# A change to a kernel

A Trainium2 kernel in raw Bass. Each change is traced through the code before it is run; then its result is given, and at the end why.

## The kernel

This version passes the check below. Parts that the changes do not touch are left out, as marked.

~~~python
from contextlib import ExitStack
import concourse.bass as bass
from concourse import mybir
F32 = mybir.dt.float32
F32R = mybir.dt.float32r
BF16 = mybir.dt.bfloat16
I32 = mybir.dt.int32
U8 = mybir.dt.uint8
ALU = mybir.AluOpType
ACT = mybir.ActivationFunctionType
AX_X = mybir.AxisListType.X
P = 128
# ... lines 13 to 15 left out
def each(engine, first, end, body):
    if end - first == 1:
        body(first)
    elif end > first:
        with engine.Fori(first, end) as i:
            body(i)
# ... lines 22 to 29 left out
def gated_cross_attention_and_moe(
    nc, x, ctx, mask, g_xattn, g_ffn, Wq, bq, Wk, bk, Wv, bv, Wo, bo,
    gate_w, W1, b1, W2, b2, sW1, sb1, sW2, sb2, out,
):
    B, SQ, D = x.shape
    SK = ctx.shape[1]
    H = 16
    DH = D // H
    E, _, F = W1.shape
    NT = B * SQ // P
    TB = SQ // P
    C = D // P
    FC = F // P
    HC = H // C
    CTX = B * SK
    SCALE = float(DH) ** -0.5
    HK = H * SK
    CHUNKS, NPAIR = [], 0
    for j in range(0, HK, P):
        h0, h1 = j // SK, (min(j + P, HK) - 1) // SK + 1
        CHUNKS.append((h0, h1, NPAIR, min(P, HK - j)))
        NPAIR += h1 - h0
    NCH = len(CHUNKS)
    PARTS = ((0, 4), (4, 8), (8, NCH))
    FIRST = 3
    PAIRS = H // 2
# ... lines 56 to 62 stand in the diff
    NB = NT - NA
    NR = (TOP * NT * P + E * (P - 1)) // P
    TILES = NA + NR + NB
    R0, R1 = NA, NA + NR
    PH = E + 2
# ... lines 68 to 75 stand in the diff
    rows_v = rows.rearrange("(t p) d -> t p d", p=P)
    y_v = routed_y.rearrange("(t p) d -> t p d", p=P)
    chunked = lambda w: w.rearrange("(c p) n -> p c n", p=P)
    W1_v = W1.rearrange("e (c p) f -> e p c f", p=P)
    W2_v = W2.rearrange("e (c p) h -> e p c h", p=P)
    with ExitStack() as stack:
        def sb(name, shape, dt=F32, where=stack):
            return where.enter_context(nc.sbuf_tensor(name, shape, dt))
        def sem(name):
            return stack.enter_context(nc.semaphore(name))
# ... lines 86 to 93 left out
        stage2 = sb("stage2", [P, FC, D])
        ident = sb("ident", [P, P])
        ones = sb("ones", [P, P], BF16)
        before = sb("before", [P, P], BF16)
# ... lines 98 to 128 left out
        kstack = a("kstack", [P, GROUPED, C, CTX], F32R)
        kd = a("kd", [P, 2, GROUPED, C, 2, SK], F32R)
        kT = kd[:].rearrange("p n g c h k -> p (n g c h k)").rearrange("p (s c n) -> p s c n", s=2, c=C)
        qstack = a("qstack", [P, 2, GROUPED, C, P], F32R)
        vals = x2[0:SK].rearrange("k t d -> k (t d)")[:, NT * D - B * H * (DH + 1):].rearrange(
            "k (h b d) -> k h b d", b=B, d=DH + 1)
        spread_v = a("spread_v", [P, NPAIR, B, DH + 1])
        early = stage1[:].rearrange("p c f -> p (c f)")
# ... lines 137 to 145 stand in the diff
        rstd = a("rstd", [P, NT])
        nw = a("nw", [P, 3, NT])
        xn = a("xn", [P, 2, D])
# ... lines 149 to 151 left out
        prob = front[:, 0:H * SK].rearrange("p (h k) -> p h k", k=SK)
        probT = a("probT", [P, NCH, P])
# ... lines 154 to 189 left out
        half = sb("half", [P, 2, NT])
        ps = stack.enter_context(nc.psum_tensor("ps", [P, 8, 512], F32))
        HG = (6, 6, 4)
        p_s12 = ps[:, 0:2, 0:HG[0] * SK].rearrange("p n (h k) -> p n h k", k=SK)
        p_s3 = ps[:, 2, 0:HG[2] * SK].rearrange("p (h k) -> p h k", k=SK)
        H12 = HG[0] + HG[1]
        BANK_PAIRS = HG[0] // 2
        part_bank = (3, 4, 3)
        p_in = ps[:, 5, 0:D]
# ... lines 199 to 205 stand in the diff
        p_x = ps[:, 5, 0:D].rearrange("p (c q) -> p c q", q=P)
        p_place = ps[:, 7, 0:(NT + 1) * E].rearrange("p (t e) -> p t e", e=E)
# ... lines 208 to 214 stand in the diff
            stage1_in stage2_in b1_in b2_in w1h_in w2h_in split_w1 split_w2 w1_ready w2_ready
            xT_ps xT_hi xT_lo h_ps h_add h_act hT_ps hT_hi hT_lo y_ps y_mid y_sum y_done y_stored
            g_mid out_ready out_stored""".split()
        S = {n: sem(n) for n in names}
# ... lines 219 to 222 left out
        def qrow(t, part, c):
            return qT[:, bass.ds(t % 2, 1), part, c, :].rearrange("p o q -> p (o q)")
        def stacked(row, g):
# ... lines 226 to 231 stand in the diff
        def _(sp):
            sp.dma_start(ctx_r[:, 0:NCT - 1, :],
                         ctx_v[0:(NCT - 1) * P, :].rearrange("(t p) d -> p t d", p=P)).then_inc(S["ctx_in"], 16)
# ... lines 235 to 237 left out
            sp.dma_start(xres[:, 0:FIRST, :], x_v[:, 0:FIRST, :]).then_inc(S["x_in0"], 16)
# ... lines 239 to 243 left out
            def load_rows(i, parity, kind):
                if not isinstance(i, int) or i >= 2:
                    sp.wait_ge(S["xT_ps"], i - 1)
                if kind == "routed":
                    src = rows_v[bass.ds(i - R0, 1)].rearrange("o p d -> (o p) d")
                else:
                    src = x2[:, bass.ds(i if kind == "early" else i - NR, 1), :].rearrange("p o d -> p (o d)")
                sp.dma_start(xrow[:, parity, :], src).then_inc(xrow_in[parity], 16)
            def move_keys():
                sp.wait_ge(S["k_zero"], 1)
                sp.wait_ge(S["kT_sb"], 2 * C)
                for g in range(GROUPED):
                    sp.dma_start(stacked(0, g), keys_of(0, g)).then_inc(S["k_stacked"], 16)
                sp.wait_ge(S["kT_lo"], 2 * C)
                for g in range(GROUPED // 2):
                    sp.dma_start(stacked(1, g), keys_of(1, g)).then_inc(S["k_stacked"], 16)
            def move_queries(t, parity):
                sp.wait_ge(S["q_sb"], t + 1)
                met(sp)
                there = q_moved_to[bass.ds(t, 1)].rearrange("o p s c q -> (o p) s c q")
                sp.dma_start(there, qT[:, parity]).then_inc(S["q_moved"], 16)
                if not isinstance(t, int) or t >= 2:
                    sp.wait_ge(S["s_ps"], t - 1)
                sp.wait_ge(S["q_moved"], 16 * t + 16)
                for row, part in enumerate((0, 0, 1)):
                    sp.dma_start(qstack[row * ROWS:(row + 1) * ROWS, parity, :, :, :].bitcast(F32),
                                 there[:, part].rearrange("(g r) c q -> r g c q", r=ROWS)
# ... lines 271 to 276 left out
            sp.wait_ge(S["ones_set"], 1)
# ... lines 278 to 285 left out
            SHARE = -(-NR // NB)
            for n in range(NB):
# ... lines 288 to 290 left out
                part = rows_v[n * SHARE:min((n + 1) * SHARE, NR)]
                sp.dma_start(part.rearrange("t p d -> p t d"), zeros[:].unsqueeze(1).to_broadcast(
                    [P, part.shape[0], D])).then_inc(S["rows_zeroed"], 16)
# ... lines 294 to 303 left out
            each(sp, 0, NT // 2 - 1, store_pair)
# ... lines 305 to 311 left out
        def _(pool):
            def load_w1(p, src):
                pool.dma_start(stage1[:], src).then_inc(S["stage1_in"], 16)
            def load_w2(p, src):
                pool.dma_start(stage2[:], src).then_inc(S["stage2_in"], 16)
            sW1_v, sW2_v = chunked(sW1), chunked(sW2)
            pool.memset(ident[:], 0.0).then_inc(S["consts"], 1)
            pool.memset(ones[:], 1.0).then_inc(S["consts"], 1)
# ... lines 320 to 326 stand in the diff
            pool.affine_select(out=ident[:], in_=ident[:], compare_op=ALU.not_equal, fill=1.0, base=0,
                               pattern=[[-1, P]], channel_multiplier=1).then_inc(S["consts"], 1)
            pool.affine_select(out=before[:], in_=before[:], compare_op=ALU.is_gt, fill=0.0, base=0,
# ... lines 330 to 350 stand in the diff
            pool.dma_start(kstack[ONE:ONE + 1, :, :], mask.rearrange("b k -> (b k)").unsqueeze(0).unsqueeze(0).to_broadcast(
                [1, PAIRS, CTX])).then_inc(S["mask_in"], 16)
# ... lines 353 to 359 stand in the diff
                some = slice(half * (GROUPED // 2), (half + 1) * (GROUPED // 2))
                one = [P, PAIRS // 2, 2, SK]
                pool.tensor_tensor(
                    kd[:, b % 2, some, :, :, :].rearrange("p g c h k -> p (g c) h k"),
                    kstack[:, some, :, b * SK:(b + 1) * SK].bitcast(F32).rearrange("p g c k -> p (g c) k"
                                                                                 ).unsqueeze(2).to_broadcast(one),
                    headsel[:].unsqueeze(1).unsqueeze(3).to_broadcast(one), ALU.mult
                ).then_inc(S["kd_ready"], 1)
            def normal(t):
                pool.wait_ge(S["ln_newton"], 4 * (1 + (t >= FIRST) + (t >= NT // 2)))
                pool.wait_ge(S["xn_ready"], t)
                pool.wait_ge(S["xnT_ps"], t - 1)
                pool.tensor_scalar(xn[:, t % 2, :], xres[:, t, :], mv[:, t, 0:1], rstd[:, t:t + 1],
                                   ALU.subtract, ALU.mult).then_inc(S["xn_ready"], 1)
            def add_bo(t0, t1):
                pool.wait_ge(S["bo_scaled"], 1)
                pool.wait_ge(S["xn_ready"], t1)
                pool.tensor_tensor(xres[:, t0:t1, :], xres[:, t0:t1, :],
                                   bo_bc[:].unsqueeze(1).to_broadcast([P, t1 - t0, D]), ALU.add
                                   ).then_inc(S["bo_added"], t1 - t0)
            def normal_two(t):
# ... lines 381 to 384 left out
                pool.tensor_scalar(x2row[:], xres[:, t, :], mv2[:, 0:1], nw2[:, 3:4], ALU.subtract, ALU.mult
# ... lines 386 to 400 left out
            def load_quarter_2(s, src, q):
                pool.dma_start(quarter_2(stage2, q), quarter_2(src, q)).then_inc(S["stage2_in"], 16)
# ... lines 403 to 408 left out
            def split_quarter_2(p, q):
                pool.wait_ge(S["stage2_in"], 64 * p + 64)
                pool.wait_ge(S["w2h_in"], 64 * p + 64)
                pool.tensor_tensor(quarter_2(w2hl[:, p, :, D:2 * D], q), quarter_2(stage2, q),
# ... lines 413 to 422 left out
            def split_w2(p, s):
# ... lines 424 to 426 left out
                pool.tensor_tensor(both[:, :, D:2 * D], stage2[:], both[:, :, 0:D].bitcast(F32),
# ... lines 428 to 440 left out
                pool.sem_inc(S["w2_ready"], 1)
            shared_b = (sb1.partition_broadcast(P), sb2.partition_broadcast(P))
            expert_b = lambda e: (b1[bass.ds(e, 1), :].rearrange("o f -> (o f)").partition_broadcast(P),
# ... lines 444 to 496 stand in the diff
                    normal_two(t - 2)
                if 5 <= t + 4 < NT:
                    normal(t + 4)
                if 2 <= t // 2 + 2 < B:
                    key_diag(t // 2 + 2, t % 2)
                if 5 <= t + 4 < NT:
                    add_bo(t + 4, t + 5)
# ... lines 504 to 509 stand in the diff
                    load_quarter_2(0, sW2_v, t - 5)
                    split_quarter_1(0, t - 5)
                if t == 9:
                    pool.wait_ge(S["split_w1"], 4)
                    ready_1(0)
                    load_b1(1, expert_b(0)[0])
                    load_b2(1, expert_b(0)[1])
                if 9 <= t < 13:
                    load_quarter_1(1, first_w1, t - 9)
                    split_quarter_2(0, t - 9)
                if t == 13:
                    pool.wait_ge(S["split_w2"], 4)
                    ready_2(0)
                if 13 <= t < 15:
                    load_quarter_2(1, first_w2, t - 13)
            for t in range(NT + 2):
                step(t)
# ... lines 527 to 539 left out
            pool.iota(tile_i[:], pattern=[[1, TILES], [0, PH - 1]], base=0, channel_multiplier=0).then_inc(S["tiles_set"], 1)
# ... lines 541 to 580 left out
        def _(pe):
            mm = nc.tensor.matmul
            pe.wait_ge(S["consts"], 9)
            pe.wait_ge(S["zero_set"], 1)
            pe.wait_ge(S["ctx_in"], 32)
            for k in range(NCT):
                n = min(P, CTX - k * P)
                dst = ps[:, k, :]
# ... lines 589 to 594 left out
            for n in range(2):
                pe.wait_ge(S["ctxT_sb"], (-(-HALF // P), NCT)[n])
                for co in range(C):
                    for ci in range(C):
                        last = mm(ps[:, k_banks[C * n + co], 0:HALF], wk[:, ci, co * P:(co + 1) * P],
# ... lines 600 to 605 stand in the diff
                        last = mm(dst[:, (b % 2) * D:(b % 2 + 1) * D], ctxT[:, ci, b * SK:(b + 1) * SK], wv[:, ci, :],
# ... lines 607 to 612 stand in the diff
                                               ident[0:E, 0:E])
                last.then_inc(S["gT_ps"], 1)
            def turn_rows(i, parity):
# ... lines 616 to 625 left out
            def up(i, p, s):
                pe.wait_ge(S["w1_ready"], p + 1)
                pe.wait_ge(S["xT_lo"], i + 1)
                for n in range(2):
                    if not isinstance(i, int) or i >= 1:
                        pe.wait_ge(S["h_add"], 2 * i - 1 + n)
                    part = lambda w, c: w[:, bass.ds(s, 1), c, n * (F // 2):(n + 1) * (F // 2)].rearrange(
                        "p o f -> p (o f)")
                    for c in range(C):
                        mm(p_h[:, n, :], xTh[:, c, :], part(w1l, c), start=c == 0, stop=False)
                        mm(p_h[:, n, :], xTh[:, c, :], part(w1h, c), start=False, stop=False)
                        last = mm(p_h[:, n, :], xTl[:, c, :], part(w1h, c), start=False, stop=c == C - 1)
                    last.then_inc(S["h_ps"], 1)
            def down(i, p, s):
                pe.wait_ge(S["w2_ready"], p + 1)
                if not isinstance(i, int) or i >= 1:
                    pe.wait_ge(S["y_sum"], i)
                for c in range(FC):
                    if c % (FC // 2) == 0:
                        pe.wait_ge(S["hT_lo"], 2 * i + 1 + c // (FC // 2))
                    part = lambda n: w2hl[:, bass.ds(s, 1), c, 0:n].rearrange("p o f -> p (o f)")
                    mm(p_y, hTh[:, c, :], part(2 * D), start=c == 0, stop=False)
                    last = mm(p_y[:, 0:D], hTl[:, c, :], part(D), start=False, stop=c == FC - 1)
                last.then_inc(S["y_ps"], 1)
            def norm_in(t, parity, bank=p_wo):
                pe.wait_ge(S["xn_ready"], t + 1)
                for c in range(C):
                    last = nc.tensor.transpose(bank[:, c * P:(c + 1) * P], xn[:, parity, c * P:(c + 1) * P], ident[:])
                last.then_inc(S["xnT_ps"], 1)
            def queries(t):
                pe.wait_ge(S["xnT_sb"], t + 1)
                for co in range(C):
                    for ci in range(C):
                        last = mm(p_in[:, co * P:(co + 1) * P], wq[:, ci, co * P:(co + 1) * P], xnT[:, ci, :],
                                  start=ci == 0, stop=ci == C - 1)
                last.then_inc(S["q_ps"], 1)
            def scores(t, parity):
                if not isinstance(t, int) or t >= 1:
                    pe.wait_ge(S["p_sub"], t)
                pe.wait_ge(q_stacked[parity], 48 * (t // 2) + 48)
                b = t // TB
                pe.wait_ge(S["kd_ready"], 2 * b + 2)
                for j in range(PAIRS):
                    c, g = j // GROUPED, j % GROUPED
                    last = mm(ps[:, j // BANK_PAIRS, (j % BANK_PAIRS) * 2 * SK:(j % BANK_PAIRS + 1) * 2 * SK],
# ... lines 671 to 673 left out
                last.then_inc(S["s_ps"], 1)
            def turn_probs(t, g):
                if g == 0:
                    pe.wait_ge(S["p_exp"], t + 1)
                    if not isinstance(t, int) or t >= 1:
                        pe.wait_ge(S["pt_sb"], 3 * t)
                if g == 2:
                    pe.wait_ge(S["pt_sb"], 3 * t + 1)
# ... lines 682 to 686 left out
                last.then_inc(S["pt_ps"], 1)
            def attend(t, j0, j1):
# ... lines 689 to 693 left out
                g = [n for n, (a0, a1) in enumerate(PARTS) if a0 < j1 <= a1][0]
                pe.wait_ge(S["pt_sb"], 3 * t + g + 1)
                for j in range(j0, j1):
                    h0, h1, at, n = CHUNKS[j]
                    last = mm(p_o[:, h0:h1, :], probT[0:n, j, :],
                              spread_v[0:n, at:at + h1 - h0, bass.ds(t // TB, 1), :].rearrange("k n o d -> k (n o) d"),
                              start=False, stop=j == NCH - 1)
                if j1 == PARTS[g][1]:
                    last.then_inc(S["pv_part"], 1)
            def turn_heads(t):
                pe.wait_ge(S["o_norm"], t + 1)
                if not isinstance(t, int) or t >= 1:
# ... lines 706 to 709 left out
            def project(t):
                pe.wait_ge(S["oT_sb"], t + 1)
                for c in range(C):
                    last = mm(p_wo, oT[:, c, :], wo[:, c, :], start=c == 0, stop=c == C - 1)
# ... lines 714 to 719 left out
            def route_logits(t):
                pe.wait_ge(S["x2T_sb"], t + 1)
                for c in range(C):
                    last = mm(p_l, x2T[:, c, :], gateT[:, c, :], start=c == 0, stop=c == C - 1)
                last.then_inc(S["l_ps"], 1)
            def step(t, parity):
                known = isinstance(t, int)
                ok = lambda u: not known or 0 <= u < NT
                if ok(t - 3):
                    pe.wait_ge(S["q_sb"], t + 3 if ok(t + 2) else NT)
                    route_logits(t - 3)
                if known and t == 0:
                    pe.wait_ge(S["gate_w_in"], 16)
                    pe.wait_ge(S["q_sb"], 3)
# ... lines 734 to 740 left out
                if known and t == NT - 1:
# ... lines 742 to 746 left out
                if ok(t - 1):
                    pe.wait_ge(S["xnT_sb"], t + 4 if ok(t + 3) else NT)
                    turn_heads(t - 1)
                if ok(t - 2):
                    if ok(t - 3):
                        pe.wait_ge(S["l_sb"], t - 2)
                    if known and t == NT - 1:
                        pe.wait_ge(S["xT_lo"], 1)
# ... lines 755 to 764 stand in the diff
                        pe.wait_ge(S["x2T_sb"], t - 1)
                    if known and t == 0:
                        pe.wait_ge(S["gT_sb"], 1)
# ... lines 768 to 770 left out
                if ok(t):
                    attend(t, 4, 8)
                    attend(t, 8, NCH)
                if known and t == NT - 1:
# ... lines 775 to 779 left out
            values((0, 1))
            pe.wait_ge(S["q_sb"], 1)
            norm_in(1, 1, p_in)
# ... lines 783 to 797 stand in the diff
            for t in range(NT - 3, NT + 3):
                step(t, t % 2)
            def places():
                pe.wait_ge(S["chosen_set"], 1)
                mm(p_place, before[:], chosen[:], start=True, stop=False)
                for u in range(NT):
                    last = mm(p_place[:, u + 1:NT + 1, :], ones[:],
                              chosen[:, u:u + 1, :].to_broadcast([P, NT - u, E]), start=False, stop=u == NT - 1)
                last.then_inc(S["rank_ps"], 1)
            def phase_at(i):
                if isinstance(i, int) and i < R0:
                    return 0, 0
                if isinstance(i, int) and i >= R1:
# ... lines 811 to 813 left out
            def tile(i, parity, now=None, last=None, between=None):
                known = isinstance(i, int)
                turn_hidden(i - 1)
                if not known or i < TILES:
# ... lines 818 to 820 left out
                if not known or i < TILES - 1:
# ... lines 822 to 833 left out
        def _(act):
# ... lines 835 to 843 left out
            def keys_hi(m):
                act.wait_ge(S["kT_ps"], m + 1)
                n, co = m // C, m % C
                act.activation(kT[:, 0, co, n * CTX // 2:(n + 1) * CTX // 2], ps[:, k_banks[m], 0:CTX // 2],
                               ACT.Identity, bias=bkT[:, co:co + 1]).then_inc(S["kT_sb"], 1)
            def deviations(part, t0, t1):
                act.wait_ge(S["ln_mv"], t1)
                act.activation(lnv[:, t0:t1], mv[:, t0:t1, 1], ACT.Ln, bias=eps[:, 0:1]).then_inc(S["ln_log"], 1)
                act.wait_ge(S["ln_log"], part + 1)
                act.activation(rstd[:, t0:t1], lnv[:, t0:t1], ACT.Exp, scale=-0.5).then_inc(S["ln_rstd"], 1)
            def norm_in(t, bank=p_wo):
                act.wait_ge(S["xnT_ps"], t + 1)
                act.activation(xnT[:].rearrange("p c q -> p (c q)"), bank, ACT.Copy).then_inc(S["xnT_sb"], 1)
            def queries(t):
                act.wait_ge(S["q_ps"], t + 1)
                if not isinstance(t, int) or t >= 2:
                    act.wait_ge(S["q_moved"], 16 * (t - 1))
# ... lines 861 to 863 left out
                last.then_inc(S["q_hi"], 1)
            def exponent(t):
                act.wait_ge(S["p_sub"], t + 1)
                act.activation(front[:, 0:H * SK], front[:, 0:H * SK], ACT.Exp, scale=SCALE).then_inc(S["p_exp"], 1)
            def turned_probs(t, g):
                act.wait_ge(S["pt_ps"], 3 * t + g + 1)
                if not isinstance(t, int) or t >= 1:
                    act.wait_ge(S["pv_part"], 3 * t + g - 2)
                j0, j1 = PARTS[g]
                act.activation(probT[:, j0:j1, :], ps[:, part_bank[g], 0:(j1 - j0) * P].rearrange(
                    "p (j q) -> p j q", q=P), ACT.Copy).then_inc(S["pt_sb"], 1)
            def turned_heads(t):
                act.wait_ge(S["oT_ps"], t + 1)
                act.activation(oT[:].rearrange("p c q -> p (c q)"), p_wo, ACT.Copy).then_inc(S["oT_sb"], 1)
            def rows_hi(i):
                act.wait_ge(S["xT_ps"], i + 1)
                act.activation(xTh, p_x, ACT.Copy).then_inc(S["xT_hi"], 1)
            def turned_x2(t):
                act.wait_ge(S["x2T_ps"], t + 1)
                if not isinstance(t, int) or t >= 1:
                    act.wait_ge(S["l_ps"], t)
                act.activation(x2T[:].rearrange("p c q -> p (c q)"), p_in, ACT.Copy).then_inc(S["x2T_sb"], 1)
            def deviation(t):
# ... lines 887 to 896 left out
                act.activation(nw2[:, 2:3], nw2[:, 1:2], ACT.Identity, scale=nw2[:, 0:1], bias=one_half[:, 0:1]
                               ).then_inc(S["nw_c"], 1)
                act.wait_ge(S["nw_c"], t + 1)
# ... lines 900 to 906 stand in the diff
                if isinstance(t, int) and t == NT - 1:
                    rows_hi(0)
                if ok(t):
                    turned_probs(t, 0)
                    turned_probs(t, 1)
                if ok(t - 1):
                    turned_heads(t - 1)
                if ok(t - 2):
                    turned_x2(t - 2)
                if ok(t):
                    turned_probs(t, 2)
                if ok(t + 3):
                    queries(t + 3)
                if ok(t + 1):
                    exponent(t + 1)
                if ok(t - 1):
                    deviation(t - 1)
            for m in range(C):
                keys_hi(m)
# ... lines 926 to 938 stand in the diff
            act.dma_start(xres[:, FIRST:NT // 2, :], x_v[:, FIRST:NT // 2, :]).then_inc(S["x_in1"], 16)
# ... lines 940 to 953 stand in the diff
                for n in range(2):
                    act.wait_ge(S["hT_ps"], 2 * i + n + 1)
                    act.activation(hTh[:, n * (FC // 2):(n + 1) * (FC // 2), :], p_hT[:, n, :, :],
                                   ACT.Copy).then_inc(S["hT_hi"], 1)
# ... lines 958 to 964 left out
            def tile(i, store=False):
                known = isinstance(i, int)
                if not known or i >= 1:
# ... lines 968 to 970 left out
                if not known or i < TILES:
                    gelu(i)
                if not known or i < TILES - 1:
# ... lines 974 to 978 left out
            each(act, 2, R0 + 2, tile)
            each(act, R0 + 2, R1 + 2, lambda i: tile(i, True))
            each(act, R1 + 2, TILES - 1, tile)
# ... lines 982 to 984 left out
        def _(dve):
# ... lines 986 to 990 left out
            dve.memset(vals[:, :, :, DH:DH + 1], 1.0)
            dve.wait_ge(S["consts"], 8)
            ts(iota_far[:], iota_i[:], -FAR, None, ALU.add).then_inc(S["far_set"], 1)
            for k in range(NCT):
                n = min(P, CTX - k * P)
                dve.wait_ge(S["ctxT_ps"], k + 1)
                dve.tensor_copy(ctxT[:, :, k * P:k * P + n],
                                ps[:, k, 0:C * P].rearrange("p (c q) -> p c q", q=P)[:, :, 0:n]
                                ).then_inc(S["ctxT_sb"], 1)
            def statistics(t0, t1):
                for t in range(t0, t1):
                    dve.bn_stats(stats[:, t, :], xres[:, t, :]).then_inc(S["ln_stats"], 1)
            def moments(t0, t1):
                for t in range(t0, t1):
                    dve.wait_ge(S["ln_stats"], t + 1)
                    dve.bn_aggr(mv[:, t, :], stats[:, t, :]).then_inc(S["ln_mv"], 1)
            def keys_lo(m):
                dve.wait_ge(S["kT_sb"], m + 1)
                n, co = m // C, m % C
                part = slice(n * CTX // 2, (n + 1) * CTX // 2)
                stt(kT[:, 1, co, part], ps[:, k_banks[m], 0:CTX // 2], bkT[:, co:co + 1],
                    kT[:, 0, co, part].bitcast(F32), ALU.add, ALU.subtract).then_inc(S["kT_lo"], 1)
            def values(n):
                src = ps[0:SK, v_banks[n], :]
                dve.wait_ge(S["v_ps"], n + 1)
                tt(vals[:, :, 2 * n:2 * n + 2, 0:DH].rearrange("k h b d -> k b h d"),
                   src.rearrange("k (b h d) -> k b h d", b=2, d=DH),
                   bv_bc[0:SK, :].rearrange("k (h d) -> k h d", d=DH).unsqueeze(1).to_broadcast([SK, 2, H, DH]),
                   ALU.add).then_inc(S["v_sb"], 1)
            def newton(part, t0, t1):
                dve.wait_ge(S["ln_rstd"], part + 1)
                n = 4 * part
                tt(nw[:, 0, t0:t1], rstd[:, t0:t1], rstd[:, t0:t1], ALU.mult).then_inc(S["ln_newton"], 1)
                dve.wait_ge(S["ln_newton"], n + 1)
                stt(nw[:, 1, t0:t1], mv[:, t0:t1, 1], EPS, nw[:, 0, t0:t1], ALU.add, ALU.mult
                    ).then_inc(S["ln_newton"], 1)
                dve.wait_ge(S["ln_newton"], n + 2)
                ts(nw[:, 2, t0:t1], nw[:, 1, t0:t1], -0.5, 1.5, ALU.mult, ALU.add).then_inc(S["ln_newton"], 1)
                dve.wait_ge(S["ln_newton"], n + 3)
                tt(rstd[:, t0:t1], rstd[:, t0:t1], nw[:, 2, t0:t1], ALU.mult).then_inc(S["ln_newton"], 1)
                dve.wait_ge(S["ln_newton"], n + 4)
# ... lines 1032 to 1035 left out
            def norm_in(t):
                if t >= 2:
                    dve.wait_ge(S["xnT_ps"], t - 1)
                ts(xn[:, t % 2, :], xres[:, t, :], mv[:, t, 0:1], rstd[:, t:t + 1], ALU.subtract, ALU.mult
                   ).then_inc(S["xn_ready"], 1)
            def queries_lo(t):
                dve.wait_ge(S["q_hi"], t + 1)
# ... lines 1043 to 1045 left out
                last.then_inc(S["q_sb"], 1)
            def score_max(t):
                dve.wait_ge(S["s_ps"], t + 1)
                dve.tensor_reduce(smax[:, 0:H12].rearrange("p (n h) -> p n h", n=2), p_s12, AX_X, ALU.max)
                dve.tensor_reduce(smax[:, H12:H], p_s3, AX_X, ALU.max).then_inc(S["s_max"], 1)
            def score_sub(t):
                if not isinstance(t, int) or t >= 1:
                    dve.wait_ge(S["pt_ps"], 3 * t)
                dve.wait_ge(S["s_max"], t + 1)
                tt(prob[:, 0:H12, :].rearrange("p (n h) k -> p n h k", n=2), p_s12,
                   smax[:, 0:H12].rearrange("p (n h) -> p n h", n=2).unsqueeze(3).to_broadcast([P, 2, HG[0], SK]),
                   ALU.subtract)
                tt(prob[:, H12:H, :], p_s3, smax[:, H12:H].unsqueeze(2).to_broadcast([P, HG[2], SK]),
                   ALU.subtract).then_inc(S["p_sub"], 1)
            def normalise(t):
                dve.wait_ge(S["pv_part"], 3 * t + 3)
                dve.reciprocal(rsum[:], p_o[:, :, DH]).then_inc(S["o_sum"], 1)
                if not isinstance(t, int) or t >= 1:
                    dve.wait_ge(S["oT_ps"], t)
                dve.wait_ge(S["o_sum"], t + 1)
                tt(o_n[:].rearrange("p (h d) -> p h d", d=DH), p_o[:, :, 0:DH],
                   rsum[:].unsqueeze(2).to_broadcast([P, H, DH]), ALU.mult).then_inc(S["o_norm"], 1)
            def residual(t):
                dve.wait_ge(S["wo_ps"], t + 1)
                if not isinstance(t, int):
                    met(dve)
                dve.wait_ge(S["bo_added"], t + 1)
                stt(row(xres, t), p_wo, tgate[:, 0:1], row(xres, t), ALU.mult, ALU.add).then_inc(S["x1_mid"], 1)
# ... lines 1074 to 1078 left out
                if not isinstance(t, int) or t >= 1:
# ... lines 1080 to 1085 left out
            def hidden_lo(i):
                for n in range(2):
                    dve.wait_ge(S["hT_hi"], 2 * i + n + 1)
                    part = slice(n * (FC // 2), (n + 1) * (FC // 2))
                    tt(hTl[:, part, :], p_hT[:, n, :, :], hTh[:, part, :].bitcast(F32), ALU.subtract
# ... lines 1091 to 1100 left out
            def step(t):
                ok = lambda u: not isinstance(t, int) or 0 <= u < NT
                if ok(t - 3):
                    keep_logits(t - 3)
                if isinstance(t, int) and t == NT - 1:
                    rows_lo(0)
                if isinstance(t, int) and t == NT:
                    add_b1(0, 0)
                if ok(t + 1):
                    score_max(t + 1)
                if ok(t + 1):
                    score_sub(t + 1)
                if ok(t + 3):
                    queries_lo(t + 3)
                if ok(t - 1):
                    residual(t - 1)
# ... lines 1117 to 1128 stand in the diff
            for m in range(C):
                keys_lo(m)
            newton(0, 0, FIRST)
            norm_in(0)
# ... lines 1133 to 1139 stand in the diff
            dve.wait_ge(S["bv_in"], 16)
# ... lines 1141 to 1157 stand in the diff
            for t in range(3):
                step(t)
            each(dve, 3, NT - 4, step)
            for t in range(NT - 4, NT + 3):
                step(t)
# ... lines 1163 to 1167 left out
            bc = lambda ap: ap.unsqueeze(2).to_broadcast([P, NT, E])
            far = iota_far[:].unsqueeze(1).to_broadcast([P, NT, E])
# ... lines 1170 to 1172 left out
            for k in range(TOP):
# ... lines 1174 to 1176 left out
                then(tt(rt[:], rt[:], far, ALU.mult))
                then(dve.tensor_reduce(pick[:, k, :], rt[:], AX_X, ALU.min))
                then(tt(hot[:, k, :, :], far, bc(pick[:, k, :]), ALU.is_equal))
                if k == 0:
                    then(stt(lg2[:], hot[:, 0, :, :], -1e30, logits[:], ALU.mult, ALU.add))
# ... lines 1182 to 1184 left out
            def result(i, s, kind):
# ... lines 1186 to 1188 left out
                if kind == "routed":
                    if not isinstance(i, int) or i > R0:
                        dve.wait_ge(S["y_stored"], 16 * (i - R0))
                if kind == "late" and i == R1:
                    dve.wait_ge(S["y_stored"], 16 * NR)
                tt(yrow[:], p_y[:, D:2 * D], ysum[:], ALU.add).then_inc(S["y_sum"], 1)
                if kind != "routed":
                    t = i if kind == "early" else i - NR
                    dve.wait_ge(S["y_sum"], i + 1)
                    if isinstance(t, int) and t == NT - 1:
                        dve.wait_ge(S["out_ready"], NT)
                    stt(row(xres, t), yrow[:], tgate[:, 1:2], row(xres, t), ALU.mult, ALU.add
                        ).then_inc(S["y_done"], 1)
            def phase_at(i):
                if isinstance(i, int) and i < R0:
                    return 0
                if isinstance(i, int) and i >= R1:
                    return (PH - 1) % 2
                return dve.value_load(phase_of[0:1, bass.ds(i, 1)], min_val=0, max_val=PH - 1) % 2
            def combine(t):
                dve.wait_ge(g_in[t // 2], 16 * 2 * TOP)
                dve.wait_ge(S["y_done"], min(t + 1, NT - 1))
                for k in range(TOP):
                    if k == 1:
                        dve.wait_ge(S["g_mid"], t + 1)
                    stt(xres[:, t, :], gath[:, t, k, :], share[:, k, t:t + 1], xres[:, t, :], ALU.mult, ALU.add
                        ).then_inc(S["g_mid"] if k == 0 else S["out_ready"], 1)
            COMBINED = ((), (0, 1), (2, 3, 4), (5, 6, 7), (8, 9, 10), (11, 12), (13, 14, 15))
            assert len(COMBINED) == NB
            def tile(i, kind, now=None, last=None, combined=(), between=None):
                known = isinstance(i, int)
# ... lines 1220 to 1291 left out
~~~

## The check

Each version is built for the chip and then run in the instruction-level simulator with its race detector on. The run must end, and the outputs must be finite and agree with the reference within bounds. A version can fail by a data race, a semaphore race, a deadlock, NaN or inf, wrong values, a read of memory that it has not written, or a refusal by the build. The simulator fills memory that was never written with NaN and refuses most reads of bytes that still belong to an earlier tile.

## Change 1, to the kernel above

~~~diff
--- before.py
+++ after.py
@@ -56,7 +56,14 @@
     ROWS = 2 * DH
     ONE = 3 * ROWS
     GROUPED = P // ROWS
-    GROUPS = ((0, 2), (2, B))
+    BH = B // 2
+    WIDE = BH * (DH + 1)
+    PER = 512 // WIDE
+    SETS = [(n * PER, min((n + 1) * PER, NPAIR)) for n in range(-(-NPAIR // PER))]
+    PAIR_OF = [(j, h) for j, (h0, h1, _, _) in enumerate(CHUNKS) for h in range(h0, h1)]
+    MID = P
+    SHIFTED = 2 * P + SK + 3
+    assert len(SETS) == 4 and MID + max(j * P - h * SK for j, h in PAIR_OF) + P <= SHIFTED
     assert (P, TB, C, HC * DH) == (128, 2, 2, P) and MASKED * SCALE == -1e30
     TOP = 2
     NA = NT // 2 + 1
@@ -68,8 +75,6 @@
     rows = nc.dram_tensor("routed_x", (NR * P, D), F32, kind="Internal").ap()
     routed_y = nc.dram_tensor("routed_y", (NR * P, D), F32, kind="Internal").ap()
     q_moved_to = nc.dram_tensor("moved_q", (NT, P, 2, C, P), F32, kind="Internal").ap()
-    v_moved_to = [nc.dram_tensor(f"moved_v{n}", (HK, (b1 - b0) * (DH + 1)), F32, kind="Internal").ap()
-                  for n, (b0, b1) in enumerate(GROUPS)]
     x_v = x.rearrange("b (j p) d -> p (b j) d", p=P)
     out_v = out.rearrange("b (j p) d -> p (b j) d", p=P)
     ctx_v = ctx.rearrange("b k d -> (b k) d")
@@ -137,9 +142,7 @@
         ctxT = early[:, 0:C * CTX].rearrange("p (c n) -> p c n", c=C)
         wk = early[:, C * CTX:C * CTX + C * D].rearrange("p (c n) -> p c n", c=C)
         wv = stage2[:, 0:C, :]
-        compact = stage2[:].rearrange("p c d -> p (c d)")[:, C * D:C * D + NCH * B * (DH + 1)].rearrange(
-            "p (j n) -> p j n", j=NCH)
-        pairmask = a("pairmask", [P, NPAIR])
+        shifted = stage2[:].rearrange("p c d -> p (c d)")[:, C * D:C * D + SHIFTED]
         stats = xrow[:, 1, 0:NT * 6].rearrange("p (t n) -> p t n", n=6)
         mv = a("mv", [P, NT, 2])
         lnv = a("lnv", [P, NT])
@@ -199,7 +202,7 @@
         p_l = ps[:, 5, 0:E]
         p_wo = ps[:, 6, 0:D]
         p_o = ps[:, 7, 0:H * (DH + 1)].rearrange("p (h d) -> p h d", d=DH + 1)
-        k_banks, v_banks = (0, 1, 2, 7), (3, 4, 6, 7)
+        k_banks, v_banks, sel_banks = (0, 1, 2, 7), (0, 1, 2, 0), (3, 4, 6, 7)
         p_h = ps[:, 0:2, :]
         p_hT = ps[:, 2:4, :].rearrange("p n (c q) -> p n c q", q=P)
         p_y = ps[:, 4, :]
@@ -208,7 +211,7 @@
         names = """consts x_in0 x_in1 x_in2 ctx_in wk_in wv_in wq_in wo_in bk_in bq_in mask_in gate_w_in bv_in bo_in zero_set rows_zeroed gate_tanh
             ctxT_ps ctxT_sb kT_ps kT_sb kT_lo gates_in v_ps v_sb gT_ps gT_sb
             ln_stats ln_mv ln_log ln_rstd ln_newton far_set
-            k_stacked k_stacked_act k_zero ones_set sel_set q_moved kd_ready xn_ready xnT_ps xnT_sb q_ps q_hi q_sb s_ps s_max p_sub p_exp pt_ps pt_sb pv_part v_moved v_back v_spread
+            k_stacked k_stacked_act k_stacked_pool k_zero ones_set sel_set q_moved kd_ready xn_ready xnT_ps xnT_sb q_ps q_hi q_sb s_ps s_max p_sub p_exp pt_ps pt_sb pv_part v_sel v_spread v_spread_act
             o_sum o_norm oT_ps oT_sb wo_ps x1_mid st2_done mv2_done ln2_log r2_done
             nw_a nw_b nw_c nw_d bo_scaled bo_added x2_ready x2_out x2T_ps x2T_sb l_ps l_sb
             route tiles_set chosen_set rank_ps share_in share_tanh tables_set slots_set scattered
@@ -226,6 +229,10 @@
             return kstack[row * ROWS:(row + 1) * ROWS, g, :, :].bitcast(F32)
         def keys_of(part, g):
             return kT[g * ROWS:(g + 1) * ROWS, part, :, :].bitcast(F32)
+        def spread_of(half, n):
+            q0, q1 = SETS[n]
+            return (spread_v[:, q0:q1, half * BH:(half + 1) * BH, :].rearrange("k q b d -> k q (b d)"),
+                    ps[:, sel_banks[n], 0:(q1 - q0) * WIDE].rearrange("k (q n) -> k q n", n=WIDE))
         def met(engine):
             engine.wait_ge(S["zero_set"], 1)
         @block.sync
@@ -320,7 +327,7 @@
             pool.memset(before[:], 1.0).then_inc(S["consts"], 1)
             pool.memset(headmask[:], 1.0).then_inc(S["consts"], 1)
             pool.memset(headsel[:], MASKED).then_inc(S["consts"], 1)
-            pool.memset(pairmask[:], 1.0).then_inc(S["consts"], 1)
+            pool.memset(shifted, 0.0).then_inc(S["consts"], 1)
             pool.memset(earlier[:], 1.0).then_inc(S["consts"], 1)
             pool.iota(iota_i[:], pattern=[[1, E]], base=0, channel_multiplier=0).then_inc(S["consts"], 1)
             pool.wait_ge(S["consts"], 8)
@@ -330,21 +337,13 @@
                                pattern=[[1, P]], channel_multiplier=-1).then_inc(S["consts"], 1)
             pool.affine_select(out=headmask[:], in_=headmask[:], compare_op=ALU.is_ge, fill=0.0, base=0,
                                pattern=[[-DH, HC]], channel_multiplier=1).then_inc(S["consts"], 1)
-            for j, (h0, h1, at, _) in enumerate(CHUNKS):
-                m = pairmask[:, at:at + h1 - h0]
-                ge = pool.affine_select(out=m, in_=m, compare_op=ALU.is_ge, fill=0.0, base=j * P - h0 * SK,
-                                        pattern=[[-SK, h1 - h0]], channel_multiplier=1)
-            ge.then_inc(S["consts"], 1)
+            pool.affine_select(out=shifted, in_=shifted, compare_op=ALU.not_equal, fill=1.0, base=MID,
+                               pattern=[[-1, SHIFTED]], channel_multiplier=1).then_inc(S["consts"], 1)
             pool.affine_select(out=earlier[:], in_=earlier[:], compare_op=ALU.is_gt, fill=0.0, base=0,
                                pattern=[[1, E], [-1, E]], channel_multiplier=0).then_inc(S["consts"], 1)
             pool.wait_ge(S["consts"], 13)
             pool.affine_select(out=headmask[:], in_=headmask[:], compare_op=ALU.is_ge, fill=0.0, base=DH - 1,
                                pattern=[[DH, HC]], channel_multiplier=-1).then_inc(S["consts"], 1)
-            for j, (h0, h1, at, _) in enumerate(CHUNKS):
-                m = pairmask[:, at:at + h1 - h0]
-                le = pool.affine_select(out=m, in_=m, compare_op=ALU.is_ge, fill=0.0, base=(h0 + 1) * SK - 1 - j * P,
-                                        pattern=[[SK, h1 - h0]], channel_multiplier=-1)
-            le.then_inc(S["consts"], 1)
             pool.memset(kstack[:].bitcast(F32), 0.0).then_inc(S["k_zero"], 1)
             pool.memset(qstack[:].bitcast(F32), 1.0).then_inc(S["ones_set"], 1)
             pool.wait_ge(S["k_zero"], 1)
@@ -353,7 +352,7 @@
             pool.dma_start(bv_bc[:], bv.partition_broadcast(P)).then_inc(S["bv_in"], 16)
             pool.dma_start(gate_r, gate_w).then_inc(S["gate_w_in"], 16)
             pool.dma_start(bo_bc[:], bo.partition_broadcast(P)).then_inc(S["bo_in"], 16)
-            pool.wait_ge(S["consts"], 15)
+            pool.wait_ge(S["consts"], 14)
             def key_diag(b, half):
                 if b >= 2:
                     pool.wait_ge(S["s_ps"], TB * (b - 1))
@@ -444,53 +443,24 @@
                                   b2[bass.ds(e, 1), :].rearrange("o f -> (o f)").partition_broadcast(P))
             expert_w1 = lambda e: W1_v[bass.ds(e, 1)].rearrange("o p c f -> p (o c) f")
             expert_w2 = lambda e: W2_v[bass.ds(e, 1)].rearrange("o p c f -> p (o c) f")
+            pool.wait_ge(S["kT_sb"], 2 * C)
+            for g in range(GROUPED):
+                pool.dma_start(stacked(2, g), keys_of(0, g)).then_inc(S["k_stacked_pool"], 16)
             pool.wait_ge(S["zero_set"], 1)
             pool.wait_ge(S["mask_in"], 16)
             pool.wait_ge(S["sel_set"], 1)
-            def values_out(n):
-                b0, b1 = GROUPS[n]
-                pool.wait_ge(S["v_sb"], b1 // 2)
-                pool.dma_start(v_moved_to[n].rearrange("(h k) m -> k h m", k=SK),
-                               vals[:, :, b0:b1, :].rearrange("k h b d -> k h (b d)")).then_inc(S["v_moved"], 16)
-            def values_back(n):
-                b0, b1 = GROUPS[n]
-                pool.wait_ge(S["v_moved"], 16 * n + 16)
-                part = slice(b0 * (DH + 1), b1 * (DH + 1))
-                full = NCH - 1
-                pool.dma_start(compact[:, 0:full, part], v_moved_to[n][0:full * P].rearrange("(j r) m -> r j m", r=P)
-                               ).then_inc(S["v_back"], 16)
-                pool.dma_start(compact[0:HK - full * P, full, part], v_moved_to[n][full * P:HK]).then_inc(S["v_back"], 16)
-            def values_spread(n):
-                b0, b1 = GROUPS[n]
-                pool.wait_ge(S["v_back"], 32 * n + 32)
-                wide = (b1 - b0) * (DH + 1)
-                for j, (h0, h1, at, rows_of) in enumerate(CHUNKS):
-                    if j == NCH - 1:
-                        pool.wait_ge(S["v_spread"], NCH * n + j)
-                    pool.tensor_tensor(
-                        spread_v[0:rows_of, at:at + h1 - h0, b0:b1, :].rearrange("r w b d -> r w (b d)"),
-                        compact[0:rows_of, j, b0 * (DH + 1):b1 * (DH + 1)].unsqueeze(1).to_broadcast(
-                            [rows_of, h1 - h0, wide]),
-                        pairmask[0:rows_of, at:at + h1 - h0].unsqueeze(2).to_broadcast([rows_of, h1 - h0, wide]),
-                        ALU.mult).then_inc(S["v_spread"], 1)
-                pool.wait_ge(S["v_spread"], NCH * n + NCH)
-            values_out(0)
+            pool.wait_ge(S["k_stacked_pool"], 16 * GROUPED)
             pool.wait_ge(S["k_stacked"], 16 * (GROUPED + GROUPED // 2))
-            pool.wait_ge(S["k_stacked_act"], 16 * (GROUPED + GROUPED // 2))
+            pool.wait_ge(S["k_stacked_act"], 16 * (GROUPED // 2))
             key_diag(0, 0)
             key_diag(0, 1)
-            values_back(0)
-            values_spread(0)
-            values_out(1)
             pool.wait_ge(S["gate_tanh"], 1)
             pool.wait_ge(S["bo_in"], 16)
             pool.tensor_tensor(bo_bc[:], bo_bc[:], tgate[:, 0:1].to_broadcast([P, D]), ALU.mult).then_inc(S["bo_scaled"], 1)
             key_diag(1, 0)
             key_diag(1, 1)
-            values_back(1)
             normal(4)
             add_bo(0, 5)
-            values_spread(1)
             first_w1, first_w2 = W1_v[0], W2_v[0]
             def step(t):
                 if t >= 2:
@@ -504,6 +474,9 @@
                 if t == 0:
                     load_b1(0, shared_b[0])
                     load_b2(0, shared_b[1])
+                if t == 1:
+                    pool.wait_ge(S["v_spread"], len(SETS))
+                    pool.wait_ge(S["v_spread_act"], len(SETS))
                 if 1 <= t < 5:
                     load_quarter_1(0, sW1_v, t - 1)
                 if 5 <= t < 9:
@@ -600,6 +573,10 @@
                                   ctxT[:, ci, n * HALF:(n + 1) * HALF], start=ci == 0, stop=ci == C - 1)
                     last.then_inc(S["kT_ps"], 1)
             def values(batches):
+                if batches[0] < 6:
+                    pe.wait_ge(S["kT_lo"], batches[0] // 2 + 1)
+                else:
+                    pe.wait_ge(S["v_sb"], 1)
                 for b in batches:
                     dst = ps[0:SK, v_banks[b // 2], :]
                     for ci in range(C):
@@ -607,6 +584,19 @@
                                   start=ci == 0, stop=ci == C - 1)
                     if b % 2:
                         last.then_inc(S["v_ps"], 1)
+            def place_values(half):
+                pe.wait_ge(S["v_sb"], BH // 2 * (half + 1))
+                for n, (q0, q1) in enumerate(SETS):
+                    if half:
+                        pe.wait_ge(S["v_spread_act" if n < 2 else "v_spread"], n % 2 + 1)
+                    for q in range(q0, q1):
+                        j, h = PAIR_OF[q]
+                        at = MID + j * P - h * SK
+                        last = mm(ps[:, sel_banks[n], (q - q0) * WIDE:(q - q0 + 1) * WIDE],
+                                  shifted[0:SK, at:at + P],
+                                  vals[:, h, half * BH:(half + 1) * BH, :].rearrange("k b d -> k (b d)"),
+                                  start=True, stop=True)
+                    last.then_inc(S["v_sel"], 1)
             def turn_gate():
                 for c in range(C):
                     last = nc.tensor.transpose(p_in[:, c * E:(c + 1) * E], gate_r[:, c * P:(c + 1) * P],
@@ -755,10 +745,6 @@
                     turn_x2(t - 2)
                 if ok(t):
                     turn_probs(t, 2)
-                    if known and t == 0:
-                        pe.wait_ge(S["v_spread"], NCH)
-                    if known and t == 2:
-                        pe.wait_ge(S["v_spread"], 2 * NCH)
                     attend(t, 0, 4)
                 if ok(t + 3):
                     if ok(t - 2):
@@ -783,15 +769,20 @@
             queries(1)
             values((2, 3))
             values((4, 5))
+            values((6, 7))
             pe.wait_ge(S["kT_lo"], 2 * C)
-            values((6, 7))
+            pe.wait_ge(S["consts"], 14)
+            place_values(0)
             pe.wait_ge(S["q_sb"], 2)
             norm_in(2, 0, p_in)
             queries(2)
             pe.wait_ge(S["v_sb"], B // 2)
             pe.wait_ge(S["ones_set"], 1)
             scores(0, 0)
+            place_values(1)
             pe.wait_ge(S["wo_in"], 16)
+            pe.wait_ge(S["v_spread"], len(SETS))
+            pe.wait_ge(S["v_spread_act"], len(SETS))
             for t in range(3):
                 step(t, t % 2)
             in_pairs(pe, 3, NT - 3, step)
@@ -900,7 +891,7 @@
                 act.activation(nw2[:, 3:4], nw2[:, 2:3], ACT.Copy, scale=r2[:, 0:1]).then_inc(S["nw_d"], 1)
             def step(t):
                 ok = lambda u: not isinstance(t, int) or 0 <= u < NT
-                if isinstance(t, int) and t == 1:
+                if isinstance(t, int) and t == 2:
                     deviations(2, NT // 2, NT)
                 if ok(t + 3):
                     norm_in(t + 3)
@@ -926,13 +917,10 @@
             deviations(0, 0, FIRST)
             for m in range(C, 2 * C):
                 keys_hi(m)
-            act.wait_ge(S["k_zero"], 1)
-            act.wait_ge(S["kT_sb"], 2 * C)
-            for g in range(GROUPED):
-                act.dma_start(stacked(2, g), keys_of(0, g)).then_inc(S["k_stacked_act"], 16)
             norm_in(0, p_in)
             act.wait_ge(S["bq_in"], 16)
             queries(0)
+            act.wait_ge(S["k_zero"], 1)
             act.wait_ge(S["kT_lo"], 2 * C)
             for g in range(GROUPED // 2, GROUPED):
                 act.dma_start(stacked(1, g), keys_of(1, g)).then_inc(S["k_stacked_act"], 16)
@@ -940,14 +928,22 @@
             norm_in(1, p_in)
             queries(1)
             act.dma_start(wo[:], chunked(Wo)).then_inc(S["wo_in"], 16)
+            def spread_values(half, n):
+                act.wait_ge(S["v_sel"], len(SETS) * half + n + 1)
+                act.activation(*spread_of(half, n), ACT.Copy).then_inc(S["v_spread_act"], 1)
+            spread_values(0, 0)
+            spread_values(0, 1)
             norm_in(2, p_in)
             queries(2)
             act.dma_start(xres[:, NT // 2:NT, :], x_v[:, NT // 2:NT, :]).then_inc(S["x_in2"], 16)
             deviations(1, FIRST, NT // 2)
             exponent(0)
+            spread_values(1, 0)
+            spread_values(1, 1)
             step(0)
             step(1)
-            each(act, 2, NT - 3, step)
+            step(2)
+            each(act, 3, NT - 3, step)
             for t in range(NT - 3, NT + 2):
                 step(t)
             def hidden_hi(i):
@@ -1117,12 +1113,16 @@
                 if ok(t):
                     normalise(t)
                 if isinstance(t, int) and t == 0:
-                    statistics_late()
-            def statistics_late():
-                dve.wait_ge(S["x_in2"], 16)
-                statistics(NT // 2, NT)
-                moments(NT // 2, NT)
-                newton(2, NT // 2, NT)
+                    dve.wait_ge(S["x_in2"], 16)
+                    statistics(NT // 2, 3 * NT // 4)
+                if isinstance(t, int) and t == 1:
+                    statistics(3 * NT // 4, NT)
+                    moments(NT // 2, NT)
+                if isinstance(t, int) and t == 2:
+                    newton(2, NT // 2, NT)
+            def spread_values(half, n):
+                dve.wait_ge(S["v_sel"], len(SETS) * half + n + 1)
+                dve.tensor_copy(*spread_of(half, n)).then_inc(S["v_spread"], 1)
             dve.wait_ge(S["x_in0"], 16)
             statistics(0, FIRST)
             moments(0, FIRST)
@@ -1133,7 +1133,7 @@
             for m in range(C, 2 * C):
                 keys_lo(m)
             norm_in(1)
-            dve.wait_ge(S["consts"], 15)
+            dve.wait_ge(S["consts"], 14)
             dve.tensor_reduce(headsel[0:ONE], headmask[0:ONE].rearrange("p (g h) -> p h g", h=2), AX_X, ALU.add
                               ).then_inc(S["sel_set"], 1)
             queries_lo(0)
@@ -1141,17 +1141,21 @@
             values(0)
             queries_lo(1)
             norm_in(2)
-            dve.wait_ge(S["x_in1"], 16)
-            statistics(FIRST, NT // 2)
             values(1)
             values(2)
             values(3)
+            spread_values(0, 2)
+            spread_values(0, 3)
+            dve.wait_ge(S["x_in1"], 16)
+            statistics(FIRST, NT // 2)
+            moments(FIRST, NT // 2)
             queries_lo(2)
-            moments(FIRST, NT // 2)
+            score_max(0)
+            score_sub(0)
+            spread_values(1, 2)
+            spread_values(1, 3)
             newton(1, FIRST, NT // 2)
             norm_in(3)
-            score_max(0)
-            score_sub(0)
             dve.wait_ge(S["gate_tanh"], 1)
             dve.wait_ge(S["gT_ps"], 1)
             dve.tensor_copy(gateT[:], p_in[:, 0:C * E].rearrange("p (c e) -> p c e", e=E)).then_inc(S["gT_sb"], 1)
~~~

### Trace

1. Hunks in order.
   - Constants: `GROUPS` goes; `BH, WIDE, PER, SETS, PAIR_OF, MID, SHIFTED` come.
   - DRAM scratch `v_moved_to` goes.
   - `compact` and `pairmask` go; `shifted` is a view of `stage2` from column C*D.
   - `v_banks` becomes (0,1,2,0); `sel_banks` is (3,4,6,7).
   - Semaphores: `v_moved`, `v_back` out; `k_stacked_pool`, `v_sel`, `v_spread_act` in.
   - `spread_of` pairs a `spread_v` slice with a bank.
   - Pool constants: `shifted` memset and select; `consts` ends at 14.
   - Pool: issues `stacked(2, g)`; the spreading code goes; waits at t == 1.
   - PE: bank waits in `values`, new `place_values`, attend waits moved before `step(0)`.
   - ACT: `deviations(2)` at step 2, two spread sets per half, `step(2)` static.
   - DVE: late statistics over steps 0 to 2, spread copies, `score_max(0)` earlier.

2. Numbers. `COMBINED` ends at 15, so NT = 16, B = 8, D = 256, H = 16, DH = 16. BH = 4, WIDE = 68, PER = 7. SK is not printed; SK = 77 fits `PARTS` and the bank limits, giving NCH = 10, NPAIR = 25 and SETS (0,7),(7,14),(14,21),(21,25). The largest set is 7*68 = 476 words, inside one bank of 512. SHIFTED = 336.

3. Does `place_values` compute the spread? The select fills 1 where 128 + p - c = 0, so `shifted[p, p+128] = 1`. Output row r sums over k with at + r = k + 128, which is k = j*128 + r - h*77. For j=0, h=0: k = r, zero from r = 77. For j=0, h=1: rows 77 to 127 take k = 0 to 50. For j=9, h=15: k = r - 3, so rows 3 to 79. This is what the mask produced. The lowest `at` is at least 1; the highest at + P is at most 128 + 76 + 128 = 332, under 336. `PAIR_OF` follows the `at` numbering of `CHUNKS`, which `attend` reads.

4. Is the operand legal and finite? `shifted[0:SK, ...]` and `vals[:, h, half*4:...]` both start at partition 0, K = 77, M = 128, N = 68. `load_rows` moves `x2` and fp32 `rows_v` into the same `xrow` through SP, where the Trainium skill (DMA page) allows no cast, so `x2` and `vals` are fp32. The `DH` column of `vals` comes from a DVE memset with no increment; `v_sb` increments come from later DVE instructions, and the skill calls VectorE's queue strict FIFO. All 77 rows are written, so 0 times data stays finite.

5. Is each bank free? `values((0,1))` waits `kT_lo` 1, (2,3) waits 2, (4,5) waits 3: `keys_lo(m)` is the last reader of bank 0, 1, 2 and itself waits `kT_sb` m+1, so ACT's read is covered too. `values((6,7))` reuses bank 0 after `v_sb` 1. Bank 7 held key group m = 3; `pe.wait_ge(S["kT_lo"], 2 * C)` stands before `place_values(0)`. Banks 3 and 4 held context transposes, read under `ctxT_sb`. The printed early `norm_in` calls use `p_in`, bank 5. `scores(0,0)` into banks 0 to 2 comes after `v_sb` 4.

6. Does half 1 overwrite a bank still being read? It waits `v_spread_act` 1 and 2 for n = 0, 1 and `v_spread` 1 and 2 for n = 2, 3. ACT counts sets 0, 1 and DVE sets 2, 3, one increment each. `v_sel` runs 1 to 4 then 5 to 8; readers wait 4*half + n + 1. ACT reads banks 3 and 4 and DVE 6 and 7, so no two engines share one. Banks 3, 4, 6 and 7 pass to probabilities, `p_wo` and `p_o` only in `step(0)`, after both counts reach 4. Every placement is start and stop together, so clearing bits loses no data; the PSUM page says bits, not data, are cleared.

7. `consts`: eight memsets/iota, five selects to 13, one to 14. Printed waits 8, 9, 13, 14 agree. The second `headmask` select is number 14, and DVE reads `headmask` after 14. PE reads `shifted` after 14.

8. Key moves. Pool waits its own `k_zero`, then `kT_sb` 4, issues four DMAs and later waits 64 on their own semaphore. The other counts: SP 4 + 2 = 96, ACT 2 = 32. `key_diag(0, ...)` overwrites `kT`, which lives in `kd`, only after all three; SP's second group waited `kT_lo` 4, so DVE's reads are done too. Source and destination are both bitcast to F32.

9. Deadlock in the start-up. DVE: `values(0)`, `queries_lo(1)`, `norm_in(2)`, `values(1..3)`, `spread(0,2)`, `spread(0,3)`, statistics and moments to 8, `queries_lo(2)`, `score_max(0)`, `score_sub(0)`, `spread(1,2)`, `spread(1,3)`, `newton(1)`. PE: values, `place_values(0)`, `q_sb` 2, `queries(2)`, `scores(0)`, `place_values(1)`. ACT: `queries(1)`, `spread(0,0)`, `spread(0,1)`, `queries(2)`, `deviations(1)`, `exponent(0)`, `spread(1,0)`, `spread(1,1)`.
   - `place_values(0)` needs `v_sb` 2, produced with no spread in front.
   - `norm_in(2)` needs `q_sb` 2, from `queries_lo(1)`, ahead of the spreads.
   - ACT's `deviations(1)` needs `ln_mv` 8; DVE's moments precede `queries_lo(2)`, and their `x_in1` DMA was issued earlier on ACT.
   - `scores(0)` needs `kd_ready` 2, on Pool behind no value work now.
   - DVE's `gT_ps` wait comes after its last spread, so PE can enter `step(0)`. No cycle.

10. Late statistics. ACT `step(2)` opens with `ln_mv` 16, made at the end of DVE `step(1)`. That needs `pv_part` 6 and so `pt_sb` 6, from ACT `step(1)`. Then `newton(2)` at the end of DVE `step(2)` needs `ln_rstd` 3, from the head of ACT `step(2)`. Outside DVE, `ln_newton` 12 is first asked by Pool's `normal(8)` at Pool step 4; `normal(4..7)` ask for 8. `xrow[:, 1]` holds `stats`; DVE reads it last in `step(1)`, before `residual(1)` in `step(2)`, on which row 1 of `x2` depends.

11. Reuse of `stage1`, `stage2` and `vals`. Pool waits both spread counts at 4 at t = 1, in front of `load_quarter_1`; count 4 implies `v_sel` 7 and 8, so PE has finished with `ctxT`, `wv`, `vals` and `shifted`. The `stage2` load comes at t = 5. `shifted` spans 512 to 848, clear of `wv` at 0 to 512. Pool's `key_diag(2,0)` at t = 0 waits `s_ps` 2, which PE gives without Pool's t = 1. An unseen `consts` wait of 15 or use of `GROUPS` cannot be judged.

12. No fault stands. The riskiest new access is half 1 rewriting banks 3, 4, 6 and 7 under the ACT and DVE copies; `pe.wait_ge(S["v_spread_act" if n < 2 else "v_spread"], n % 2 + 1)` orders it. The shift arithmetic, counts and start-up order all close, so the forecast is a pass.

Verdict before the run: it passes the check (chance of passing: 87 in 100).

### Result

The version passed the check. It also gave the right result on a Trainium2 chip.

## Why change 1 passed

A near version read memory that it had not written, or went out of bounds:

~~~text
RuntimeError: Attempt to read data for sbuf tensor spread_v (id: 49) accessed memory that's partially uninitialized
~~~

From that version to this one:

~~~diff
--- before.py
+++ after.py
@@ -232,7 +232,6 @@
         def spread_of(half, n):
             q0, q1 = SETS[n]
-            deep = CHUNKS[PAIR_OF[q1 - 1][0]][3]
-            return (spread_v[0:deep, q0:q1, half * BH:(half + 1) * BH, :].rearrange("k q b d -> k q (b d)"),
-                    ps[0:deep, sel_banks[n], 0:(q1 - q0) * WIDE].rearrange("k (q n) -> k q n", n=WIDE))
+            return (spread_v[:, q0:q1, half * BH:(half + 1) * BH, :].rearrange("k q b d -> k q (b d)"),
+                    ps[:, sel_banks[n], 0:(q1 - q0) * WIDE].rearrange("k (q n) -> k q n", n=WIDE))
         def met(engine):
             engine.wait_ge(S["zero_set"], 1)
@@ -593,7 +592,7 @@
                     for q in range(q0, q1):
                         j, h = PAIR_OF[q]
-                        rows_of, at = CHUNKS[j][3], MID + j * P - h * SK
-                        last = mm(ps[0:rows_of, sel_banks[n], (q - q0) * WIDE:(q - q0 + 1) * WIDE],
-                                  shifted[0:SK, at:at + rows_of],
+                        at = MID + j * P - h * SK
+                        last = mm(ps[:, sel_banks[n], (q - q0) * WIDE:(q - q0 + 1) * WIDE],
+                                  shifted[0:SK, at:at + P],
                                   vals[:, h, half * BH:(half + 1) * BH, :].rearrange("k b d -> k (b d)"),
                                   start=True, stop=True)
~~~

One place to break is how many partitions of `spread_v` each copy writes. `SETS` cuts the pairs by bank capacity, so a set can join two chunks. With SK = 77 (inferred, not printed), set 3 holds pairs 21 to 24: 21 and 22 belong to chunk 8 (128 rows), 23 and 24 to chunk 9 (80 rows).

The near version took `deep` from the set's last pair, so set 3 was copied on 80 partitions. Partitions 80 to 127 of pairs 21 and 22 stayed unwritten. `attend` reads `spread_v[0:n, ...]` with n = 128 for chunk 8. The message names `spread_v` as partially uninitialized; the reader is likely that matmul.

Here `spread_v[:, q0:q1, ...]` writes all partitions. Its source is written too: `shifted[0:SK, at:at + P]` gives 128 output rows for every pair. `attend` reads only 80 rows of chunk 9, so the extra rows are unused. In the kernel before the change, each chunk's write `spread_v[0:rows_of, ...]` matched its read.

The deciding rule, that every byte a matmul reads must have been written, comes from the stated check and the message; the extents come from the code with the inferred SK. Order between the halves is kept by `pe.wait_ge(S["v_spread_act" if n < 2 else "v_spread"], n % 2 + 1)`.

The trace in hindsight. The forecast was right. Step 3 came nearest: its row arithmetic holds (`at` runs from 23 to 204, so at + P reaches 332 of 336), but it closed the values and never compared the partitions written with those `attend` reads. Step 12 ranked the half-1 bank rewrite riskiest; that order is sound, but the near version broke on coverage. Steps 2 and 3 rest on the inferred SK = 77. Step 11's claim that PE supplies `s_ps` 2 rests on left-out lines of the PE step, and step 6's "only in `step(0)`" partly does. The pass settles step 11's doubt about unseen uses of `GROUPS` or a `consts` wait of 15 in the simulator, and the chip run gave the right result.

To carry over. When per-chunk copies are regrouped into sets cut by bank capacity, compare the partitions each set writes with the deepest chunk in it, not its last, against what the consumer reads.
